# Half-chunk, two-slot staging of the second layer's base weight in the pair loop, with the order of work in each ACT and DVE step rearranged

A Trainium2 kernel in raw Bass, reviewed for correctness before it was run.

## The reference

~~~python
import numpy as np
import jax
import jax.numpy as jnp
def _softmax(x, axis=-1):
    return jax.nn.softmax(x, axis=axis)
def _gelu(x):
    return jax.nn.gelu(x, approximate=True)
def _silu(x):
    return jax.nn.silu(x)
def _sigmoid(x):
    return jax.nn.sigmoid(x)
def _layernorm(x, axis=-1, eps=1e-05):
    m = jnp.mean(x, axis=axis, keepdims=True)
    v = jnp.var(x, axis=axis, keepdims=True)
    return (x - m) / jnp.sqrt(v + eps)
def _scatter_add(tgt, idx, src, axis=0):
    return tgt.at[idx].add(src)
def _segment_sum(src, seg, n):
    return jax.ops.segment_sum(src, seg, n)
kernel_name = 'mk_adaln_ffn_d2_seqx_r4_892973'
def setup_inputs(seed: int=0):
    np.random.seed(seed)
    _w = jnp.asarray
    def _rec_inputs():
        import jax
        import jax.numpy as jnp
        _rk = jax.random.key(seed)
        x = -7.109e-05 + 0.9999 * jax.random.normal(jax.random.fold_in(_rk, 1), (64, 64, 1024), jnp.float32)
        _lenS = 64 - jax.random.randint(jax.random.fold_in(_rk, 7), (64,), 0, max(1, 64 // 4) + 1, jnp.int32)
        _lenS2 = 64 - jax.random.randint(jax.random.fold_in(_rk, 8), (64,), 0, max(1, 64 // 4) + 1, jnp.int32)
        itok_B_0_15 = jax.random.randint(jax.random.fold_in(_rk, 11), (64,), 0, 16, jnp.int32)
        itok_B_1_14 = jax.random.randint(jax.random.fold_in(_rk, 12), (64,), 1, 15, jnp.int32)
        return (x, itok_B_0_15, itok_B_1_14)
    x, itok_B_0_15, itok_B_1_14 = _rec_inputs()
    def _L0_cond_setup():
        import jax, jax.numpy as jnp
        import numpy as np
        B, C, T = (64, 64, 1024)
        S, D = (16, 64)
        key = jax.random.key(seed)
        k1, k2, k3 = jax.random.split(key, 3)
        x = jax.random.normal(k1, (B, C, T), dtype=jnp.float32)
        condition = jax.random.randint(k2, (B,), 0, S, dtype=jnp.int64)
        bound = float(np.sqrt(6.0 / C))
        weights = jax.random.uniform(k3, (S, C, D), dtype=jnp.float32, minval=-bound, maxval=bound)
        return {'x': x, 'condition': condition, 'weights': weights}
    _L0_cond_all = _L0_cond_setup()
    _L0_cond_in = {k: v for k, v in _L0_cond_all.items() if k in ('weights',)}
    del _L0_cond_all
    def _L0_ffn_setup():
        import jax, jax.numpy as jnp
        import numpy as np
        B_, S, D = (4, 1024, 1024)
        E, R, O = (8, 16, 1024)
        TOP_K = 2
        SCALING = 8.0 / R
        key = jax.random.key(seed)
        ks = jax.random.split(key, 5)
        x = jax.random.normal(ks[0], (B_, S, D), dtype=jnp.float32)
        router_w = jax.random.normal(ks[1], (E, D), dtype=jnp.float32) * (1.0 / np.sqrt(D))
        router_b = jax.random.normal(ks[2], (E,), dtype=jnp.float32) * 0.01
        A = jax.random.normal(ks[3], (E, R, D), dtype=jnp.float32) * (1.0 / np.sqrt(D))
        Bm = jax.random.normal(ks[4], (E, O, R), dtype=jnp.float32) * 0.02
        return {'x': x, 'router_w': router_w, 'router_b': router_b, 'A': A, 'Bm': Bm}
    _L0_ffn_all = _L0_ffn_setup()
    _L0_ffn_in = {k: v for k, v in _L0_ffn_all.items() if k in ('router_w', 'router_b', 'A', 'Bm')}
    del _L0_ffn_all
    def _L1_cond_setup():
        import jax, jax.numpy as jnp
        import numpy as np
        B, S, D_IN = (8, 512, 1024)
        A, D_OUT = (16, 1024)
        key = jax.random.key(seed)
        k1, k2, k3 = jax.random.split(key, 3)
        x = jax.random.normal(k1, (B, S, D_IN), dtype=jnp.float32)
        weight = jax.random.normal(k2, (A, D_OUT, D_IN), dtype=jnp.float32) * 0.02
        adapter_ids = jax.random.randint(k3, (B,), 0, A, dtype=jnp.int64)
        return {'x': x, 'weight': weight, 'adapter_ids': adapter_ids}
    _L1_cond_all = _L1_cond_setup()
    _L1_cond_in = {k: v for k, v in _L1_cond_all.items() if k in ('weight',)}
    del _L1_cond_all
    def _L1_ffn_setup():
        import jax, jax.numpy as jnp
        import numpy as np
        TOP_K = 2
        SCALING = 32.0 / 64.0
        key = jax.random.key(seed)
        ks = jax.random.split(key, 6)
        Bsz, S, Din, Dout, R, E = (4, 512, 1024, 1024, 64, 16)
        x = jax.random.normal(ks[0], (Bsz, S, Din), dtype=jnp.float32)
        base_w = jax.random.normal(ks[1], (Dout, Din), dtype=jnp.float32) * 0.02
        base_b = jax.random.normal(ks[2], (Dout,), dtype=jnp.float32) * 0.02
        A = jax.random.normal(ks[3], (R, Din), dtype=jnp.float32) * (1.0 / np.sqrt(Din))
        B = jax.random.normal(ks[4], (E, Dout, R), dtype=jnp.float32) * 0.02
        router_w = jax.random.normal(ks[5], (E, Din), dtype=jnp.float32) * 0.02
        return {'x': x, 'base_w': base_w, 'base_b': base_b, 'A': A, 'B': B, 'router_w': router_w}
    _L1_ffn_all = _L1_ffn_setup()
    _L1_ffn_in = {k: v for k, v in _L1_ffn_all.items() if k in ('base_w', 'base_b', 'A', 'B', 'router_w')}
    del _L1_ffn_all
    return {'x': x, 'itok_B_0_15': itok_B_0_15, 'itok_B_1_14': itok_B_1_14, 'L0_cond_weights': _L0_cond_in['weights'], 'L0_ffn_router_w': _L0_ffn_in['router_w'], 'L0_ffn_router_b': _L0_ffn_in['router_b'], 'L0_ffn_A': _L0_ffn_in['A'], 'L0_ffn_Bm': _L0_ffn_in['Bm'], 'L1_cond_weight': _L1_cond_in['weight'], 'L1_ffn_base_w': _L1_ffn_in['base_w'], 'L1_ffn_base_b': _L1_ffn_in['base_b'], 'L1_ffn_A': _L1_ffn_in['A'], 'L1_ffn_B': _L1_ffn_in['B'], 'L1_ffn_router_w': _L1_ffn_in['router_w']}
def reference(x, itok_B_0_15, itok_B_1_14, L0_cond_weights, L0_ffn_router_w, L0_ffn_router_b, L0_ffn_A, L0_ffn_Bm, L1_cond_weight, L1_ffn_base_w, L1_ffn_base_b, L1_ffn_A, L1_ffn_B, L1_ffn_router_w):
    import jax
    import jax.numpy as jnp
    def _L0_cond_ref(x, condition, weights):
        import jax, jax.numpy as jnp
        import numpy as np
        B, C, T = (64, 64, 1024)
        S, D = (16, 64)
        W = weights[condition]
        return jnp.einsum('bct,bcd->bdt', x, W)
    def _L0_ffn_ref(x, router_w, router_b, A, Bm):
        import jax, jax.numpy as jnp
        import numpy as np
        B_, S, D = (4, 1024, 1024)
        E, R, O = (8, 16, 1024)
        TOP_K = 2
        SCALING = 8.0 / R
        flat = x.reshape(-1, x.shape[-1])
        N = flat.shape[0]
        logits = flat @ router_w.T + router_b
        probs = jax.nn.softmax(logits, axis=-1)
        topv, topi = jax.lax.top_k(probs, TOP_K)
        gates = topv / jnp.sum(topv, axis=-1, keepdims=True)
        w = jnp.zeros((N, E), dtype=flat.dtype).at[jnp.arange(N)[:, None], topi].add(gates)
        h = jnp.einsum('nd,erd->ner', flat, A)
        hw = h * w[:, :, None]
        out = jnp.einsum('ner,eor->no', hw, Bm) * SCALING
        return out.reshape(*x.shape[:-1], O)
    def _L1_cond_ref(x, weight, adapter_ids):
        import jax, jax.numpy as jnp
        import numpy as np
        B, S, D_IN = (8, 512, 1024)
        A, D_OUT = (16, 1024)
        w = weight[adapter_ids]
        return jnp.einsum('bij,bkj->bik', x, w)
    def _L1_ffn_ref(x, base_w, base_b, A, B, router_w):
        import jax, jax.numpy as jnp
        import numpy as np
        TOP_K = 2
        SCALING = 32.0 / 64.0
        base_out = jnp.einsum('bsi,oi->bso', x, base_w) + base_b
        res_hidden = jnp.einsum('bsi,ri->bsr', x, A)
        logits = jnp.einsum('bsi,ei->bse', x, router_w)
        probs = jax.nn.softmax(logits, axis=-1)
        topw, topi = jax.lax.top_k(probs, TOP_K)
        topw = topw / (jnp.sum(topw, axis=-1, keepdims=True) + 1e-06)
        num_experts = B.shape[0]
        combine = jnp.sum(jax.nn.one_hot(topi, num_experts, dtype=x.dtype) * topw[..., None], axis=-2)
        delta = jnp.einsum('bse,bsr,eor->bso', combine, res_hidden, B)
        return base_out + delta * SCALING
    x = x + _L0_ffn_ref(_L0_cond_ref(x, itok_B_0_15, L0_cond_weights), L0_ffn_router_w, L0_ffn_router_b, L0_ffn_A, L0_ffn_Bm)
    x = x + _L1_ffn_ref(_L1_cond_ref(x, L1_cond_weight, itok_B_1_14), L1_ffn_base_w, L1_ffn_base_b, L1_ffn_A, L1_ffn_B, L1_ffn_router_w)
    return x
_drawn_inputs = setup_inputs
def setup_inputs(seed=0):
    import zlib
    import numpy as np
    out = dict(_drawn_inputs(seed))
    spreads = {}
    factors = {'L0_ffn_router_b': 64.0, 'L1_ffn_base_b': 3.013}
    for name, (base, spread) in spreads.items():
        noise = np.random.default_rng([zlib.crc32(name.encode()), seed]).standard_normal(out[name].shape)
        drawn = base * np.exp(spread * noise) if base else spread * noise
        out[name] = jnp.asarray(drawn.astype(out[name].dtype))
    for name, factor in factors.items():
        out[name] = (out[name] * factor).astype(out[name].dtype)
    return out
~~~

## The kernel before

This version passed the check below.

Parts that the change does not touch are left out, as marked.

~~~python
from contextlib import ExitStack
import concourse.bass as bass
from concourse import mybir
F32 = mybir.dt.float32
F32R = mybir.dt.float32r
I32 = mybir.dt.int32
ALU = mybir.AluOpType
ACT = mybir.ActivationFunctionType
AX = mybir.AxisListType
P = 128
NB, C, D = 64, 64, 1024
KC = D // P
NW = 16
E0, R0 = 8, 16
E1, R1 = 16, 64
Z0 = E0 + E0 * R0
Z1 = R1 + E1
Z2 = 2 * R1 + E1
GB = 4
GR = GB * C
GT = GR // P
NG = NB // GB
RING = 4
PAIRS_MAX = (NB + NW) // 2
SLOTS = 2 * PAIRS_MAX + 16
LATE = 6
DUMMY = NB
BIG = 3.0e38
NT = NB // 2
TOK = NB * C
NX = 2 * TOK // P + E1
FIRST = 8
MIXED = 5
KEPT = FIRST + MIXED
LAST = NT - KEPT
DRING = 4
FRING = 4
HRING = 8
T_LOAD, T_STORE, T_ADAPTER = 0, SLOTS, 2 * SLOTS
T_START = T_ADAPTER + NW + 1
T_ODD = T_START + NW + 2
T_USED = T_ODD + NW + 1
T_PLAN = T_USED + 1
T_ALONE = T_PLAN + NW + 1
T_BATCH = T_ALONE + SLOTS // 2
T_END = T_BATCH + NB
def finishes(i):
    direct = [KEPT + i - 1] if i else []
    away = [] if i == LAST else list(range(i * KEPT // LAST, (i + 1) * KEPT // LAST))
    return direct + away
ORDER = [t for i in range(LAST + 1) for t in finishes(i)]
def mixed(s):
    return [(FIRST + n // 16, n % 16) for n in range(s * MIXED * 16 // NX, (s + 1) * MIXED * 16 // NX)]
class Chain:
    def __init__(self, engine, sem, value=0):
        self.engine, self.sem, self.value = engine, sem, value
    def __call__(self, instruction):
        instruction.then_inc(self.sem, 1)
        self.value = self.value + 1
        self.engine.wait_ge(self.sem, self.value)
# ... lines 61 to 64 left out
def build(nc, xT, id0, id1, w0, p0T, rb0, b0T, w1T, baseT, q1T, bias1, out):
    acts = nc.dram_tensor("act_scratch", (2 * NB + SLOTS, P, KC * C), F32, kind="Internal").ap()
    x1s, yTs = acts[0:NB, :, :], acts[NB:2 * NB + SLOTS, :, :]
    rhs = nc.dram_tensor("rh_scratch", (NB + SLOTS, C, Z2), F32, kind="Internal").ap()
    dls = nc.dram_tensor("delta_scratch", (NX * P, D), F32, kind="Internal").ap()
    bas = nc.dram_tensor("base_scratch", (KEPT, P, D), F32, kind="Internal").ap()
    ctx = ExitStack()
    with ctx:
        def sem(name):
            return ctx.enter_context(nc.semaphore(name))
        def sb(stack, name, shape, dt=F32):
            return stack.enter_context(nc.sbuf_tensor(name, shape, dt))
# ... lines 77 to 100 left out
        with ExitStack() as s:
# ... lines 102 to 110 left out
            idx = sb(s, "idx", [P, 1280])
        base_hi = sb(ctx, "base_hi", [P, KC, D], F32R)
        base_lo = sb(ctx, "base_lo", [P, KC, D], F32R)
        with ExitStack() as s:
            hot_a = sb(s, "hot_a", [P, 2 * NT, NX], F32R)
# ... lines 116 to 118 left out
        with ExitStack() as s:
            x1t = [sb(s, f"x1t{i}", [P, 2, KC, C]) for i in range(FRING)]
            dl = [sb(s, f"dl{i}", [P, D]) for i in range(DRING)]
        raw = sb(ctx, "raw", [P, KC, D])
        xp_hi = sb(ctx, "xp_hi", [P, KC, P], F32R)
        xp_lo = sb(ctx, "xp_lo", [P, KC, P], F32R)
        xp = sb(ctx, "xp", [P, 2, 2, KC, C])
        with ExitStack() as s:
            x1g.append(sb(s, "x1g1", [P, GB, KC, C]))
        with ExitStack() as s:
            yp = sb(s, "yp", [P, D])
            yT = sb(s, "yT", [P, 2, KC, C])
        nat = [sb(ctx, f"nat{i}", [P, D]) for i in range(2)]
        with ExitStack() as s:
            b0_hi = sb(s, "b0_hi", [P, D], F32R)
            b0_lo = sb(s, "b0_lo", [P, D], F32R)
            h0_hi = sb(s, "h0_hi", [P, GR], F32R)
            h0_lo = sb(s, "h0_lo", [P, GR], F32R)
        with ExitStack() as s:
            yq_hi = sb(s, "yq_hi", [P, KC, P], F32R)
            yq_lo = sb(s, "yq_lo", [P, KC, P], F32R)
            rawb = sb(s, "rawb", [P, D])
            rhl = sb(s, "rhl", [P, Z2])
            rht = sb(s, "rht", [P, Z1])
            q2 = sb(s, "q2", [P, KC, 2 * Z1], F32R)
        with ExitStack() as s:
            lg = sb(s, "lg", [P, NT, E1])
            rt = sb(s, "rt", [P, 6, NT, E1])
            hot = sb(s, "hot", [P, NT, E1], F32R)
            hot_sum = sb(s, "hot_sum", [P, E1], F32R)
            etab_f = sb(s, "etab_f", [1, NX])
            rv = sb(s, "rv", [P, 9, NT])
            ev = sb(s, "ev", [P, 5, E1])
        with ExitStack() as s:
            hwn = [sb(s, f"hwn{i}", [P, Z2]) for i in range(HRING)]
            hwh = sb(s, "hwh", [P, 2, 2, P], F32R)
            hwl = sb(s, "hwl", [P, 2, 2, P], F32R)
        psum = ctx.enter_context(nc.psum_tensor("psum", [P, 8 * 512], F32))
        def bank(i, n=1):
            return psum[:, i * 512:(i + n) * 512]
        z_ps = bank(0)[:, 0:GT * Z0].rearrange("p (m z) -> p m z", m=GT)
        yz_ps = bank(1)[:, 0:GT * Z0].rearrange("p (m z) -> p m z", m=GT)
        h0T_ps = bank(2)[:, 0:GR]
# ... lines 162 to 197 left out
        w_lo_done = sem("w_lo_done")
        base_hi_done = sem("base_hi_done")
        base_lo_done = sem("base_lo_done")
        xp_in = sem("xp_in")
        xp_hi_done = sem("xp_hi_done")
# ... lines 203 to 214 left out
        rh_out = sem("rh_out")
        rawb_in = sem("rawb_in")
        lg_in = sem("lg_in")
        shift1 = sem("shift1")
# ... lines 219 to 308 left out
        def start_of(e, u):
            return e.value_load(table[0:1, bass.ds(T_START + u, 1)], min_val=0, max_val=PAIRS_MAX)
        def xp_of(j, total, ks, b=slice(0, 2)):
            return xp[:, bass.ds(slot_of(j, total), 1), b, ks, :].rearrange("p a b i c -> p (a b) i c")
        def alone(e, j):
            return e.value_load(table[0:1, bass.ds(T_ALONE + j, 1)], min_val=0, max_val=1)
        def slot_of(j, total):
            return (j + total) % 2
        def yps_of(j, total, h):
            return psum[:, bass.ds((slot_of(j, total) * 2 + 3 + h) * 512, 512)]
        def plan_of(e, u):
            w = e.value_load(table[0:1, bass.ds(T_PLAN + u, 1)], min_val=0, max_val=(1 << 14) - 1)
            first = nc.s_assert_within(w % 64, 0, PAIRS_MAX - 1)
            end = nc.s_assert_within((w // 64) % 64, 1, PAIRS_MAX)
            return first, end, end - 1 + w // 8192 * 64, end - (w // 4096) % 2
        @block.sync
        def _(sp):
            def load_x(g, slot):
                sp.dma_start(xg[slot][:, :, :], xT[bass.ds(g, 1), :, :, :].rearrange("g p i r -> p (g i) r")
                             ).then_inc(xg_in[slot], 16)
            sp.dma_start(p0[:, :, :], p0T).then_inc(p0_in, 16)
# ... lines 330 to 334 left out
            def store_x(g, slot):
                sp.wait_ge(x1_added, 4 * g + 4)
                sp.dma_start(x1s[bass.ds(g * GB, GB), :, :].rearrange("b p (i c) -> p b i c", c=C),
                             x1g[slot % 2][:, :, :, :]).then_inc(x1_out[slot % 2], 16)
            with sp.Fori(0, NG // RING - 1) as t:
# ... lines 340 to 347 left out
            sp.wait_ge(table_ready, 1)
            used = w_used(sp)
            total = start_of(sp, used)
            def load_pair(j):
                for h in range(2):
                    b = sp.value_load(table[0:1, bass.ds(T_LOAD + 2 * j + h, 1)], min_val=0, max_val=2 * NB + SLOTS - 1)
                    sp.dma_start(xp[:, bass.ds(slot_of(j, total), 1), h, :, :].rearrange("p a i c -> p (a i) c"),
                                 acts[bass.ds(b, 1), :, :].rearrange("b p (i c) -> p (b i) c", c=C)
                                 ).then_inc(xp_in, 16)
            def store_pair(j):
                home = [sp.value_load(table[0:1, bass.ds(T_STORE + 2 * j + h, 1)], min_val=0, max_val=NB + SLOTS - 1)
                        for h in range(2)]
                sp.wait_ge(yT_ready, 2 * j + 5)
                for h in range(2):
                    sp.dma_start(yTs[bass.ds(home[h], 1), :, :].rearrange("b p (i c) -> p (b i) c", c=C),
                                 yT[:, h, :, :]).then_inc(yT_out, 16)
                sp.wait_ge(rhl_ready, 2 * j + 5)
                for h in range(2):
                    sp.dma_start(rhs[bass.ds(home[h], 1), :, :].rearrange("b c z -> (b c) z"),
                                 rhl[h * C:(h + 1) * C, :]).then_inc(rh_out, 16)
            load_pair(1)
            sp.dma_start(rawb[:, :], baseT[0, :, :]).then_inc(rawb_in, 16)
            with sp.Fori(0, total) as j:
                sp.wait_ge(xp_lo_done, 2 * j + 2)
                sp.wait_ge(xp_in, (j + 1) * 32)
                sp.wait_ge(yT_out, j * 32 + 32)
                load_pair(j + 2)
                with sp.If(j < KC - 1):
                    chunk = baseT[bass.ds(nc.s_assert_within(j + 1, 1, KC - 1), 1), :, :].rearrange("a p d -> p (a d)")
                    sp.wait_ge(base_lo_done, j + 2)
                    sp.dma_start(rawb[:, :], chunk).then_inc(rawb_in, 16)
                store_pair(j)
            def load_y(t):
                sp.dma_start(xp[:, t % 2, :, :, :],
                             yTs[2 * t:2 * t + 2, :, :].rearrange("b p (i c) -> p b i c", c=C)
                             ).then_inc(yr_in[t % 2], 16)
            def keep(t):
                sp.wait_ge(kept_done, 2 * t + 2)
                sp.dma_start(bas[t, :, :], nat[t % 2][:, :]).then_inc(kept_out[t % 2], 16)
            sp.wait_ge(rh_out, total * 32 + 64)
            sp.dma_start(lg[:, :, :], rhs[0:NB, :, 2 * R1:Z2].rearrange("(t h) c z -> (h c) t z", h=2)
                         ).then_inc(lg_in, 16)
            sp.wait_ge(yT_out, total * 32 + 64)
            sp.wait_ge(xp_lo_done, total * 2 + 2)
            load_y(2)
            for t in range(FIRST):
                if t > 0:
                    sp.wait_ge(yl_done, 4 * t)
                    load_y(t + 2)
                keep(t)
            def batch_of(t, h):
                return sp.value_load(table[0:1, T_BATCH + 2 * t + h:T_BATCH + 2 * t + h + 1], min_val=0, max_val=NB - 1)
            def load_x1(f):
# ... lines 401 to 403 left out
                for h in range(2):
                    sp.dma_start(x1t[f % FRING][:, h, :, :],
                                 x1s[bass.ds(batch_of(t, h), 1), :, :].rearrange("b p (i c) -> p (b i) c", c=C)
                                 ).then_inc(x1t_in[f % FRING], 16)
            for s in range(NX):
# ... lines 409 to 429 left out
            def store_out(f):
                t = ORDER[f]
                sp.wait_ge(out_ready, 2 * f + 2)
                for h in range(2):
                    sp.dma_start(out[bass.ds(batch_of(t, h), 1), :, :].rearrange("b p (i c) -> p (b i) c", c=C),
                                 x1t[f % FRING][:, h, :, :]).then_inc(out_stored[f % FRING], 16)
            for f in range(FRING):
# ... lines 437 to 452 left out
        def _(pool):
# ... lines 454 to 462 left out
            pool.memset(x1g[0][0:1, 0, 0, 8:9], 0.0).then_inc(rhl_ready, 1)
            pool.memset(x1g[0][0:1, 0, 0, 9:10], 0.0).then_inc(base_lo_done, 1)
            for s in range(2):
                pool.memset(x1g[s][0:1, 0, 0, 0:1], 0.0).then_inc(x1_out[s], 16)
# ... lines 467 to 478 left out
            def w0_block(g, slot):
                for m in range(GT):
                    for h in range(2):
                        a = pool.value_load(ids0[0:1, bass.ds(g * GB + m * 2 + h, 1)], min_val=0, max_val=NW - 1)
                        last = pool.tensor_copy(w0blk[slot][h * C:(h + 1) * C, m, h * C:(h + 1) * C],
                                                w0tab[h * C:(h + 1) * C, bass.ds(a * C, C)])
                        last.then_inc(blk_ready, 1)
            def w0_blocks(t):
# ... lines 487 to 495 left out
            for i in range(KC):
                pool.dma_start(raw[:, i, :], w1T[bass.ds(a0, 1), i, :, :].rearrange("a p k -> p (a k)")
                             ).then_inc(raw_in[i], 16)
            with pool.Fori(RING // 2 + 1, NG // 2) as t:
                w0_blocks(t)
            used = w_used(pool)
            with pool.Fori(1, used + 1) as u:
                a = pool.value_load(table[0:1, bass.ds(T_ADAPTER + u, 1)], min_val=0, max_val=NW)
                for i in range(KC):
                    pool.wait_ge(w_lo_done, u * KC - KC + i + 1)
                    pool.dma_start(raw[:, i, :], w1T[bass.ds(a, 1), i, :, :].rearrange("a p k -> p (a k)")
                                   ).then_inc(raw_in[i], 16)
            pool.wait_ge(rows_done, 1)
            for s in range(NX):
                if s >= HRING:
                    pool.wait_ge(hwT_done, (s - HRING) // 2 + 1)
                pool.indirect_dma_start(
                    hwn[s % HRING][:, :], None, rhs[0:NB, :, :].rearrange("b c z -> (b c) z"),
                    bass.IndirectOffsetOnAxis(ap=rows[:, s:s + 1], axis=0)).then_inc(hwn_in[s % HRING], 16)
            for a in range(DRING):
                pool.wait_ge(dl_out[a], 16 * ((NX + DRING - 1 - a) // DRING))
            for f in range(NT):
# ... lines 518 to 520 left out
                for k, g in enumerate((ga, gb)):
                    pool.indirect_dma_start(
                        g[f % FRING][:, :], None, dls[:, :],
                        bass.IndirectOffsetOnAxis(ap=slots[:, k * NT + t:k * NT + t + 1], axis=0)
                    ).then_inc(g_in[f % FRING], 16)
        @block.scalar
        def _(act):
# ... lines 528 to 534 left out
            def w_high(i, n_in):
                act.wait_ge(raw_in[i], n_in)
                act.activation(w_hi[:, i, :], raw[:, i, :], ACT.Copy).then_inc(w_hi_done, 1)
            def z_copy(g):
                act.wait_ge(z_done, g + 1)
                act.activation(zsb[:, :, :], z_ps, ACT.Copy).then_inc(z_copied, 1)
            def group0(g, last=False):
                act.wait_ge(shift0, g + 1)
                act.activation(sm[:, 1, :, :], sm[:, 0, :, :], ACT.Exp).then_inc(exp0, 1)
                act.wait_ge(h0T_done, g + 1)
                act.activation(h0_hi[:, :], h0T_ps, ACT.Copy).then_inc(h0_hi_done, 1)
                if not last:
                    z_copy(g + 1)
            z_copy(0)
            act.wait_ge(const_in, 16 * 4)
            act.activation(b0_hi[:, :], b0raw[:, :], ACT.Copy).then_inc(const_split_hi, 1)
            act.activation(q2[:, :, 0:Z1], q1raw[:, :, :], ACT.Copy).then_inc(const_split_hi, 1)
            with act.Fori(0, NG - RING) as g:
                group0(g)
            for s in range(RING):
                for i in (2 * s, 2 * s + 1):
                    w_high(i, 16)
                group0(NG - RING + s, last=s == RING - 1)
            def x_high(j, half):
                ks = slice(half * KC // 2, (half + 1) * KC // 2)
                if isinstance(j, int):
# ... lines 561 to 563 left out
                act.activation(xp_hi[:, ks, :].rearrange("p i (b c) -> p b i c", b=2), xp_of(j, total, ks),
                               ACT.Copy).then_inc(xp_hi_done, 1)
            def y_copy(j, alone):
                act.wait_ge(yT_done, 2 * j + 2)
                if alone:
                    for h in range(2):
                        last = act.activation(yp[0:C, h * 512:(h + 1) * 512], yps_of(j, total, h)[C:P, :], ACT.Copy)
                    last.then_inc(yp_act, 1)
                else:
                    act.activation(yp[:, 0:512], yps_of(j, total, 0), ACT.Copy).then_inc(yp_act, 1)
            def y_turned(v, half):
                ks = slice(half * KC // 2, (half + 1) * KC // 2)
                src = bank(half)
                act.wait_ge(yT_done, 2 * v + half + 1)
                if half == 0:
                    act.wait_ge(rh_done, v + 1)
                act.activation(yq_hi[:, ks, :], src.rearrange("p (i r) -> p i r", r=P), ACT.Copy
                               ).then_inc(yq_hi_done, 1)
                if half == 0:
                    act.wait_ge(yT_out, 32 * v + 32)
                act.activation(yT[:, :, ks, :].rearrange("p b i c -> p i b c"),
                               src.rearrange("p (i b c) -> p i b c", b=2, c=C), ACT.Copy).then_inc(yT_ready, 1)
            def base_high(j):
                with act.If(j < KC):
                    chunk = base_hi[:, bass.ds(nc.s_assert_within(j, 0, KC - 1), 1), :].rearrange("p a d -> p (a d)")
                    act.wait_ge(rawb_in, 16 * j + 16)
                    act.activation(chunk, rawb[:, :], ACT.Copy).then_inc(base_hi_done, 1)
            def rh_part(v):
                act.wait_ge(rh_done, v + 2)
                act.wait_ge(rhl_ready, 2 * v + 1)
                act.activation(rht[:, :], rh_ps[:, Z1:2 * Z1], ACT.Copy).then_inc(rht_ready, 1)
            def step(j, lone, u_next=None):
                def w_chunks(chunks):
                    if u_next is not None:
                        for i in chunks:
                            act.wait_ge(mm_done, KC * j + i + 1)
                            act.wait_ge(raw_in[i], 16 * u_next + 16)
                            act.activation(w_hi[:, i, :], raw[:, i, :], ACT.Copy).then_inc(w_hi_done, 1)
                w_chunks(range(2))
                y_turned(j, 0)
                y_turned(j, 1)
                w_chunks(range(2, KC // 2))
                base_high(j)
                act.wait_ge(mm_done, KC * j + KC // 2)
                x_high(j + 1, 0)
                w_chunks(range(KC // 2, LATE))
                rh_part(j)
                act.wait_ge(mm_done, KC * j + KC)
                x_high(j + 1, 1)
                with act.If(j == lone):
                    y_copy(j, True)
                with act.Else():
                    y_copy(j, False)
                w_chunks(range(LATE, KC))
            act.wait_ge(table_ready, 1)
            act.wait_ge(const_split, 2)
            used = w_used(act)
            total = start_of(act, used)
            for h in range(2):
                b = act.value_load(table[0:1, T_LOAD + h:T_LOAD + h + 1], min_val=0, max_val=NB - 1)
                for s in range(2):
                    act.wait_ge(x1_out[s], (b // (2 * GB)) * 16 + 32)
                act.dma_start(xp[:, bass.ds(slot_of(0, total), 1), h, :, :].rearrange("p a i c -> p (a i) c"), x1s[bass.ds(b, 1), :, :].rearrange("b p (i c) -> p (b i) c", c=C)
                              ).then_inc(xp_first, 16)
            x_high(0, 0)
            x_high(0, 1)
            for s in range(2):
                act.wait_ge(x1_out[s], 16 + 16 * (NG // 2))
            with act.Fori(0, used) as u:
                first, end, edge, lone = plan_of(act, u)
                with act.Fori(first, end) as j:
                    with act.If(j == edge):
                        step(j, lone, u + 1)
                    with act.Else():
                        step(j, lone)
            y_turned(total, 0)
            y_turned(total, 1)
            def y_high(t, q):
# ... lines 642 to 647 left out
                ks = slice(2 * q, 2 * q + 2)
                act.activation(xp_hi[:, ks, :].rearrange("p i (b c) -> p b i c", b=2), xp[:, t % 2, :, ks, :], ACT.Copy
                               ).then_inc(yh_done, 1)
            def keep(t):
# ... lines 652 to 654 left out
                for h in range(2):
                    act.activation(nat[t % 2][:, h * 512:(h + 1) * 512], bank(3 + 2 * (t % 2) + h), ACT.Copy
                                   ).then_inc(kept_done, 1)
            def expert_high(i):
                act.wait_ge(raw_in[i], used * 16 + 16)
                for h in range(2):
                    ps, e = slice(h * R1, (h + 1) * R1), 2 * i + h
                    act.activation(experts[ps, e * D:(e + 1) * D], raw[ps, i, :], ACT.Copy).then_inc(exp_hi_done, 1)
            def hw_high(m):
                act.wait_ge(hwT_done, m + 1)
                if m >= 2:
                    act.wait_ge(x_done, 4 * m - 4)
                act.activation(hwh[:, m % 2, :, :], hwT_ps(m), ACT.Copy).then_inc(hwh_done, 1)
            act.wait_ge(mm_done, total * KC)
            expert_high(0)
# ... lines 670 to 688 left out
            for s in range(NX):
                act.wait_ge(x_done, 2 * s + 2)
                if s >= DRING:
                    act.wait_ge(dl_out[s % DRING], 16 * (s // DRING))
                act.activation(dl[s % DRING][:, 512:1024], bank(1), ACT.Copy).then_inc(dl_act, 1)
                if s % 2 == 0 and s + 2 < NX:
                    hw_high(s // 2 + 1)
# ... lines 696 to 717 left out
        def _(dve):
# ... lines 719 to 776 left out
            def index_4():
# ... lines 778 to 793 left out
                link(ts(total_f, rows_f[:, T_ODD - 1:T_ODD], 2.0, None, ALU.mult))
                link(ts(slot_iota, iota_f[0:1, 0:SLOTS], total_f, None, ALU.subtract))
                link(ts(m_f[0:1, :], slot_iota, 0.0, None, ALU.is_ge))
                link(ts(slot_iota, slot_iota, float(NB), None, ALU.add))
# ... lines 798 to 800 left out
            def second_layer_constants():
# ... lines 802 to 806 left out
                link(dve.tensor_copy(before[:, :], xp[:, 0, 1, 0:2, :].rearrange("p i c -> p (i c)")))
                tt(q2[:, :, Z1:2 * Z1], q1raw[:, :, :], q2[:, :, 0:Z1].bitcast(F32), ALU.subtract
                   ).then_inc(const_split, 1)
            def gates(link, n, desc, shift_sem, exp_sem, turn, eps):
                T = sm[:, :, :, 0:n]
                mx, k1, k2, m2, s, r, zz = (sv[:, i, :] for i in range(7))
                lg, sh, e, oh1, sh2, c, oh2, em, w = (T[:, i] for i in (2, 0, 1, 3, 4, 5, 6, 7, 8))
                link(dve.reduce_max(mx, lg, AX.X))
                tt(sh, lg, bcast(mx, 2, n), ALU.subtract).then_inc(shift_sem, 1)
                dve.wait_ge(shift_sem, turn)
                link(dve.scalar_tensor_tensor(out=c, in0=sh, scalar=0.0, in1=desc[:, :, :], op0=ALU.is_equal, op1=ALU.mult))
# ... lines 818 to 846 left out
            def hidden_low(g):
                dve.wait_ge(h0_hi_done, g + 1)
                tt(h0_lo[:, :], h0T_ps, h0_hi[:, :].bitcast(F32), ALU.subtract).then_inc(h0_lo_done, 1)
            def add_x(g, slot, part):
                if part == 0:
                    dve.wait_ge(x1_out[slot % 2], (g - slot % 2) * 8 + 16)
                for q in (2 * part, 2 * part + 1):
                    dve.wait_ge(o_done, 4 * g + q + 1)
                    ks = slice(2 * q, 2 * q + 2)
# ... lines 856 to 868 left out
            dve.wait_ge(const_split_hi, 1)
            tt(b0_lo[:, :], b0raw[:, :], b0_hi[:, :].bitcast(F32), ALU.subtract).then_inc(const_split, 1)
            hidden_low(0)
            for s, more in enumerate((index_1, index_2, index_3, index_4)):
# ... lines 873 to 879 left out
            def w_low(n, i):
                dve.wait_ge(w_hi_done, n * KC + i + 1)
                tt(w_lo[:, i, :], raw[:, i, :], w_hi[:, i, :].bitcast(F32), ALU.subtract).then_inc(w_lo_done, 1)
            for s in range(RING - 1):
                step0(NG - RING + s, s)
                for i in (2 * s, 2 * s + 1):
                    w_low(0, i)
            for part in range(2):
                add_x(NG - 1, RING - 1, part)
            for i in range(2 * RING - 2, KC):
                w_low(0, i)
            def x_low(j, half, one):
                ks = slice(half * KC // 2, (half + 1) * KC // 2)
                with dve.If(one > 0):
                    dve.wait_ge(xp_hi_done, 2 * j + half + 1)
                    tt(xp_hi[:, ks, C:P], xp_of(j, total, ks, slice(0, 1)).rearrange("p b i c -> p (b i) c"),
                       xp_hi[:, ks, 0:C].bitcast(F32),
                       ALU.subtract).then_inc(xp_lo_done, 1)
                with dve.Else():
                    dve.wait_ge(xp_hi_done, 2 * j + half + 1)
                    tt(xp_lo[:, ks, :].rearrange("p i (b c) -> p b i c", b=2), xp_of(j, total, ks),
                       xp_hi[:, ks, :].bitcast(F32).rearrange("p i (b c) -> p b i c", b=2), ALU.subtract
                       ).then_inc(xp_lo_done, 1)
            def y_copy(j, alone):
                if alone:
                    dve.wait_ge(yp_act, j + 2)
                    for h in range(2):
                        hs = slice(h * 512, (h + 1) * 512)
                        last = tt(yp[0:C, hs], yps_of(j, total, h)[0:C, :], yp[0:C, hs], ALU.add)
                    last.then_inc(yp_dve, 1)
                else:
                    dve.wait_ge(mm_done, KC * j + KC)
                    dve.wait_ge(yT_done, 2 * j + 2)
                    dve.tensor_copy(yp[:, 512:1024], yps_of(j, total, 1)).then_inc(yp_dve, 1)
            def y_turned(v, half):
                ks = slice(half * KC // 2, (half + 1) * KC // 2)
                dve.wait_ge(yT_ready, 2 * v + half + 2)
                tt(yq_lo[:, ks, :], bank(half).rearrange("p (i r) -> p i r", r=P), yq_hi[:, ks, :].bitcast(F32),
                   ALU.subtract).then_inc(yq_lo_done, 1)
            def base_low(j):
                with dve.If(j < KC):
                    i = bass.ds(nc.s_assert_within(j, 0, KC - 1), 1)
                    dve.wait_ge(base_hi_done, j + 1)
                    tt(base_lo[:, i, :].rearrange("p a d -> p (a d)"), rawb[:, :],
                       base_hi[:, i, :].rearrange("p a d -> p (a d)").bitcast(F32), ALU.subtract
                       ).then_inc(base_lo_done, 1)
            def rh_sum(v):
                dve.wait_ge(rht_ready, v + 1)
                dve.wait_ge(rh_out, 32 * v + 32)
                tt(rhl[:, 0:2 * R1].rearrange("p (a r) -> p a r", a=2), bcast(rh_ps[:, 0:R1], 1, 2),
                   bcast(rht[:, 0:R1], 1, 2), ALU.add).then_inc(rhl_ready, 1)
                tt(rhl[:, 2 * R1:Z2], rh_ps[:, R1:Z1], rht[:, R1:Z1], ALU.add).then_inc(rhl_ready, 1)
            def step(j, lone, u_next=None):
                def low_chunks(chunks):
                    if u_next is not None:
                        for i in chunks:
                            w_low(u_next, i)
                low_chunks(range(2))
                y_turned(j, 0)
                y_turned(j, 1)
                low_chunks(range(2, KC // 2))
                base_low(j)
                one = alone(dve, j + 1)
                x_low(j + 1, 0, one)
                low_chunks(range(KC // 2, LATE))
                rh_sum(j)
                x_low(j + 1, 1, one)
                with dve.If(j == lone):
                    y_copy(j, True)
                with dve.Else():
                    y_copy(j, False)
                low_chunks(range(LATE, KC))
            dve.wait_ge(table_ready, 1)
            used = w_used(dve)
            total = start_of(dve, used)
            one = alone(dve, 0)
            x_low(0, 0, one)
            x_low(0, 1, one)
            for s in range(2):
                dve.wait_ge(x1_out[s], 16 + 16 * (NG // 2))
            with dve.Fori(0, used) as u:
                first, end, edge, lone = plan_of(dve, u)
                with dve.Fori(first, end) as j:
                    with dve.If(j == edge):
                        step(j, lone, u + 1)
                    with dve.Else():
                        step(j, lone)
            y_turned(total, 0)
            y_turned(total, 1)
            def y_low(t, q):
                dve.wait_ge(yh_done, 4 * t - 3 + q)
                ks = slice(2 * q, 2 * q + 2)
                tt(xp_lo[:, ks, :].rearrange("p i (b c) -> p b i c", b=2), xp[:, t % 2, :, ks, :],
                   xp_hi[:, ks, :].bitcast(F32).rearrange("p i (b c) -> p b i c", b=2), ALU.subtract
                   ).then_inc(yl_done, 1)
            def expert_low(i):
                for h in range(2):
                    ps, other, e = slice(h * R1, (h + 1) * R1), slice((1 - h) * R1, (2 - h) * R1), 2 * i + h
                    dve.wait_ge(exp_hi_done, e + 1)
                    tt(experts[other, e * D:(e + 1) * D], raw[ps, i, :], experts[ps, e * D:(e + 1) * D].bitcast(F32),
                       ALU.subtract).then_inc(exp_lo_done, 1)
            rl = Chain(dve, route_chain)
            sh, ex, tmp, oh1, sh2, oh2 = (rt[:, i, :, :] for i in range(6))
# ... lines 983 to 986 left out
            def choose_first():
                dve.wait_ge(lg_in, 16)
                rl(dve.reduce_max(mx, lg[:, :, :], AX.X))
                tt(sh, lg[:, :, :], bcast(mx, 2, E1), ALU.subtract).then_inc(shift1, 1)
                dve.wait_ge(shift1, 1)
                rl(dve.scalar_tensor_tensor(out=tmp, in0=sh, scalar=0.0, in1=rank, op0=ALU.is_equal, op1=ALU.mult))
# ... lines 993 to 1056 left out
            def hw_low(m):
                dve.wait_ge(hwh_done, m + 1)
                tt(hwl[:, m % 2, :, :], hwT_ps(m), hwh[:, m % 2, :, :].bitcast(F32), ALU.subtract
                   ).then_inc(hwl_done, 1)
            expert_low(0)
# ... lines 1062 to 1148 left out
        def _(pe):
# ... lines 1150 to 1261 left out
                                                 w_hi[:, i, hs], w_lo[:, i, hs], i == 0, i == KC - 1)
                        else:
                            mm(yps, xp_hi[:, i, :], w_hi[:, i, hs], start=i == 0, stop=False,
                               skip_group_check=True)
                            last = mm(yps, xp_hi[:, i, :], w_lo[:, i, hs], start=False, stop=i == KC - 1,
                                      skip_group_check=True)
                    last.then_inc(mm_done, 1)
                    if i == 1:
                        turn(j)
                    if i == 5:
                        rh_of(j)
            pe.wait_ge(const_split, 2)
            used = w_used(pe)
            total = start_of(pe, used)
            with pe.Fori(0, used) as u:
                first, end, _edge, lone = plan_of(pe, u)
                with pe.Fori(first, end) as j:
                    with pe.If(j == lone):
                        y_of_pair(j, u * KC, False)
                    with pe.Else():
                        y_of_pair(j, u * KC, True)
            pe.wait_ge(base_lo_done, KC + 1)
            def base_part(t, n):
                k, h = n // 2, n % 2
                if n == 0 and t >= 2:
                    if t - 2 < KEPT:
                        pe.wait_ge(kept_done, 2 * t - 2)
                    else:
                        pe.wait_ge(base_taken, 2 * (t - 2 - KEPT) + 2)
                if t == 0:
                    if n % 8 == 0:
                        pe.wait_ge(xp_lo_done, total * 2 + n // 8 + 1)
                elif n % 4 == 0:
                    pe.wait_ge(yl_done, 4 * t - 3 + n // 4)
                hs = slice(h * 512, (h + 1) * 512)
                last = split_product(bank(3 + 2 * (t % 2) + h), xp_hi[:, k, :], xp_lo[:, k, :],
                                     base_hi[:, k, hs], base_lo[:, k, hs], k == 0, k == KC - 1)
                if n % 4 == 3:
                    last.then_inc(y_used, 1)
            def rank_sums():
                pe.wait_ge(hot_ready, 1)
                mm(bank(0), before[:, :], hot[:, :, :].rearrange("p t e -> p (t e)"), start=True, stop=False,
                   skip_group_check=True)
# ... lines 1305 to 1325 left out
            def expert(s):
                e = pe.value_load(etab[0:1, s:s + 1], min_val=0, max_val=E1 - 1)
                pe.wait_ge(hwl_done, s // 2 + 1)
                for h in range(2):
                    if s > 0:
                        pe.wait_ge(dl_act if h else dl_dve, s)
                    m = experts[:, bass.ds(e * D + h * 512, 512)]
                    mm(bank(h), hwh[:, s // 2 % 2, s % 2, :], m, start=True, stop=False, skip_group_check=True)
                    mm(bank(h), hwl[:, s // 2 % 2, s % 2, :], m, start=False, stop=True, skip_group_check=True
# ... lines 1335 to 1373 left out
def kernel(**inputs):
# ... lines 1375 to 1381 left out
    arrays = {
# ... lines 1383 to 1389 left out
        "w1T": np.concatenate([adapters, experts_b]).reshape(NW + 1, KC, P, D),
        "baseT": a["L1_ffn_base_w"].T.reshape(KC, P, D),
        "q1T": chunked(np.concatenate([a["L1_ffn_A"], a["L1_ffn_router_w"]]).T),
        "bias1": a["L1_ffn_base_b"].reshape(KC, P).T,
# ... lines 1394 to 1396 left out
    for name, array in arrays.items():
        array = np.ascontiguousarray(array)
        feeds[name] = array
        args.append(nc.dram_tensor(name, array.shape, mybir.dt.from_np(array.dtype), kind="ExternalInput").ap())
    out = nc.dram_tensor("out", (NB, P, KC * C), F32, kind="ExternalOutput").ap()
# ... lines 1402 to 1405 left out
~~~

## The change

The base weight is split into high and low float32r parts while the adapter pairs run. This version spreads that split over 16 half-chunks (`PARTS = 2 * KC`) instead of 8 whole chunks, and turns `rawb` into two slots so that the load of one half overlaps the split of the other. The smaller split moves to the end of each step, and `y_copy` now runs before the second half of the next pair's `x_high` / `x_low`, so that work the tensor engine waits for is issued sooner. The tensor engine's wait before the base product is raised to `PARTS + 1`.

~~~diff
--- before.py
+++ after.py
@@ -35,8 +35,10 @@
 LAST = NT - KEPT
 DRING = 4
 FRING = 4
 HRING = 8
+HALF = D // 2
+PARTS = 2 * KC
 T_LOAD, T_STORE, T_ADAPTER = 0, SLOTS, 2 * SLOTS
 T_START = T_ADAPTER + NW + 1
 T_ODD = T_START + NW + 2
 T_USED = T_ODD + NW + 1
@@ -136,9 +138,9 @@
             h0_lo = sb(s, "h0_lo", [P, GR], F32R)
         with ExitStack() as s:
             yq_hi = sb(s, "yq_hi", [P, KC, P], F32R)
             yq_lo = sb(s, "yq_lo", [P, KC, P], F32R)
-            rawb = sb(s, "rawb", [P, D])
+            rawb = sb(s, "rawb", [P, 2, HALF])
             rhl = sb(s, "rhl", [P, Z2])
             rht = sb(s, "rht", [P, Z1])
             q2 = sb(s, "q2", [P, KC, 2 * Z1], F32R)
         with ExitStack() as s:
@@ -365,18 +367,21 @@
                 for h in range(2):
                     sp.dma_start(rhs[bass.ds(home[h], 1), :, :].rearrange("b c z -> (b c) z"),
                                  rhl[h * C:(h + 1) * C, :]).then_inc(rh_out, 16)
             load_pair(1)
-            sp.dma_start(rawb[:, :], baseT[0, :, :]).then_inc(rawb_in, 16)
+            for n in range(2):
+                sp.dma_start(rawb[:, n, :], baseT[0, :, n * HALF:(n + 1) * HALF]).then_inc(rawb_in, 16)
             with sp.Fori(0, total) as j:
                 sp.wait_ge(xp_lo_done, 2 * j + 2)
                 sp.wait_ge(xp_in, (j + 1) * 32)
                 sp.wait_ge(yT_out, j * 32 + 32)
                 load_pair(j + 2)
-                with sp.If(j < KC - 1):
-                    chunk = baseT[bass.ds(nc.s_assert_within(j + 1, 1, KC - 1), 1), :, :].rearrange("a p d -> p (a d)")
+                with sp.If(j < PARTS - 2):
+                    n = nc.s_assert_within(j, 0, PARTS - 3)
+                    part = baseT[bass.ds(n // 2 + 1, 1), :, bass.ds(n % 2 * HALF, HALF)].rearrange("a p d -> p (a d)")
+                    home = rawb[:, bass.ds(n % 2, 1), :].rearrange("p a d -> p (a d)")
                     sp.wait_ge(base_lo_done, j + 2)
-                    sp.dma_start(rawb[:, :], chunk).then_inc(rawb_in, 16)
+                    sp.dma_start(home, part).then_inc(rawb_in, 16)
                 store_pair(j)
             def load_y(t):
                 sp.dma_start(xp[:, t % 2, :, :, :],
                              yTs[2 * t:2 * t + 2, :, :].rearrange("b p (i c) -> p b i c", c=C)
@@ -583,12 +588,14 @@
                     act.wait_ge(yT_out, 32 * v + 32)
                 act.activation(yT[:, :, ks, :].rearrange("p b i c -> p i b c"),
                                src.rearrange("p (i b c) -> p i b c", b=2, c=C), ACT.Copy).then_inc(yT_ready, 1)
             def base_high(j):
-                with act.If(j < KC):
-                    chunk = base_hi[:, bass.ds(nc.s_assert_within(j, 0, KC - 1), 1), :].rearrange("p a d -> p (a d)")
+                with act.If(j < PARTS):
+                    n = nc.s_assert_within(j, 0, PARTS - 1)
+                    part = base_hi[:, :, :].rearrange("p k d -> p (k d)")[:, bass.ds(n * HALF, HALF)]
+                    home = rawb[:, bass.ds(n % 2, 1), :].rearrange("p a d -> p (a d)")
                     act.wait_ge(rawb_in, 16 * j + 16)
-                    act.activation(chunk, rawb[:, :], ACT.Copy).then_inc(base_hi_done, 1)
+                    act.activation(part, home, ACT.Copy).then_inc(base_hi_done, 1)
             def rh_part(v):
                 act.wait_ge(rh_done, v + 2)
                 act.wait_ge(rhl_ready, 2 * v + 1)
                 act.activation(rht[:, :], rh_ps[:, Z1:2 * Z1], ACT.Copy).then_inc(rht_ready, 1)
@@ -602,20 +609,20 @@
                 w_chunks(range(2))
                 y_turned(j, 0)
                 y_turned(j, 1)
                 w_chunks(range(2, KC // 2))
-                base_high(j)
                 act.wait_ge(mm_done, KC * j + KC // 2)
                 x_high(j + 1, 0)
                 w_chunks(range(KC // 2, LATE))
                 rh_part(j)
                 act.wait_ge(mm_done, KC * j + KC)
-                x_high(j + 1, 1)
                 with act.If(j == lone):
                     y_copy(j, True)
                 with act.Else():
                     y_copy(j, False)
+                x_high(j + 1, 1)
                 w_chunks(range(LATE, KC))
+                base_high(j)
             act.wait_ge(table_ready, 1)
             act.wait_ge(const_split, 2)
             used = w_used(act)
             total = start_of(act, used)
@@ -916,14 +923,15 @@
                 dve.wait_ge(yT_ready, 2 * v + half + 2)
                 tt(yq_lo[:, ks, :], bank(half).rearrange("p (i r) -> p i r", r=P), yq_hi[:, ks, :].bitcast(F32),
                    ALU.subtract).then_inc(yq_lo_done, 1)
             def base_low(j):
-                with dve.If(j < KC):
-                    i = bass.ds(nc.s_assert_within(j, 0, KC - 1), 1)
+                with dve.If(j < PARTS):
+                    n = nc.s_assert_within(j, 0, PARTS - 1)
+                    low, high = (b[:, :, :].rearrange("p k d -> p (k d)")[:, bass.ds(n * HALF, HALF)]
+                                 for b in (base_lo, base_hi))
+                    home = rawb[:, bass.ds(n % 2, 1), :].rearrange("p a d -> p (a d)")
                     dve.wait_ge(base_hi_done, j + 1)
-                    tt(base_lo[:, i, :].rearrange("p a d -> p (a d)"), rawb[:, :],
-                       base_hi[:, i, :].rearrange("p a d -> p (a d)").bitcast(F32), ALU.subtract
-                       ).then_inc(base_lo_done, 1)
+                    tt(low, home, high.bitcast(F32), ALU.subtract).then_inc(base_lo_done, 1)
             def rh_sum(v):
                 dve.wait_ge(rht_ready, v + 1)
                 dve.wait_ge(rh_out, 32 * v + 32)
                 tt(rhl[:, 0:2 * R1].rearrange("p (a r) -> p a r", a=2), bcast(rh_ps[:, 0:R1], 1, 2),
@@ -937,19 +945,19 @@
                 low_chunks(range(2))
                 y_turned(j, 0)
                 y_turned(j, 1)
                 low_chunks(range(2, KC // 2))
-                base_low(j)
                 one = alone(dve, j + 1)
                 x_low(j + 1, 0, one)
                 low_chunks(range(KC // 2, LATE))
                 rh_sum(j)
-                x_low(j + 1, 1, one)
                 with dve.If(j == lone):
                     y_copy(j, True)
                 with dve.Else():
                     y_copy(j, False)
+                x_low(j + 1, 1, one)
                 low_chunks(range(LATE, KC))
+                base_low(j)
             dve.wait_ge(table_ready, 1)
             used = w_used(dve)
             total = start_of(dve, used)
             one = alone(dve, 0)
@@ -1279,9 +1287,9 @@
                     with pe.If(j == lone):
                         y_of_pair(j, u * KC, False)
                     with pe.Else():
                         y_of_pair(j, u * KC, True)
-            pe.wait_ge(base_lo_done, KC + 1)
+            pe.wait_ge(base_lo_done, PARTS + 1)
             def base_part(t, n):
                 k, h = n // 2, n % 2
                 if n == 0 and t >= 2:
                     if t - 2 < KEPT:
~~~

## The check

The check is the build for the chip, then a run in the instruction-level simulator with its race detector on. The run must end, and the outputs must be finite and agree with the reference within bounds. The ways it can end:

A. it passes
B. a data race: two accesses to the same memory (SBUF, PSUM or DRAM) that nothing orders, a PSUM bank conflict among them
C. a semaphore race: a wait that different increments can meet, or an increment or clear that is not ordered with a wait and can change what the wait sees
D. deadlock or hang: instructions wait on each other for ever, whether the build finds the cycle, the simulator stops, or the run times out
E. NaN or inf turns up in an output or on the way
F. wrong values: finite, but they differ from the reference by more than the check allows
G. a read of memory that was never written or still holds another tile's data, or an access out of bounds
H. the build refuses the kernel: no space, an operand or instruction that the hardware rules do not allow, or a check of the builder such as low-precision accumulation
I. the chip stops the program with an error

## The review, before the run

**Indices: safe.** SP preloads parts 0 and 1. Trip j (0 to 13) loads part j+2 from chunk `n // 2 + 1`, half `n % 2`, into slot `n % 2`. Since (j+2)//2 = j//2+1 and (j+2)%2 = j%2, parts 2 to 15 follow. The last is chunk 7, columns 512 to 1023, in bounds. ACT and DVE address `base_hi` / `base_lo` flat at n*512, which matches chunk n//2, half n%2.

**Coverage: safe.** `total` is at least 32 because 64 batches form pairs, so all 16 parts run. `base_lo_done` starts at 1 from the pool memset and ends at 17, which meets `pe.wait_ge(base_lo_done, PARTS + 1)`.

**Slot reuse: safe.** Part j+2 overwrites part j's slot after `sp.wait_ge(base_lo_done, j + 2)`, meaning `base_low(j)` is done. `base_low(j)` itself waits for `base_high(j)`, so both readers are finished.

**Deadlock: none found.** SP trip j now waits for the end of DVE step j. That step needs `rh_out` ≥ 32j+32, pair j+1 and part j. All were issued in earlier trips or before the loop. `store_pair(j)` already waits for step j+1, so SP is not held longer than before.

**Reordered steps: safe.** `y_copy(j)` waits only on `yT_done`, `mm_done` or `yp_act`, none of which needs `x_high(j+1, 1)`. `xp_hi` is still overwritten after `mm_done` ≥ KC*j+KC. Each semaphore's increments keep their order.

**Space and aliasing: safe.** `rawb` keeps its 4 KiB per partition. Its first loads stay behind SP's waits on `x1_out` for all groups, and the last use is step 15 of at least 32. That is long before the routing tensors reuse the region.

**Numerics and uninitialised reads.** The arithmetic is the same split, only in halves. No new unwritten region is read if the loads are properly awaited.

**Least trusted: `rawb_in`.** It is still one semaphore, but two loads can now be in flight on it. Before the change, chunk j+1 was issued only after `base_low(j)`, so chunk j's 16 increments had all arrived.

Now the preload issues parts 0 and 1 back to back, each with `.then_inc(rawb_in, 16)`. ACT's `act.wait_ge(rawb_in, 16 * j + 16)` at j=0 asks for 16 out of a possible 32. Ten increments from part 0 and six from part 1 meet it while slot 0 is incomplete.

The Trainium skill, "DMA: Bandwidth & Descriptors", says a DMA's increments come from engines that finish independently. It warns that two DMAs in flight on one semaphore can satisfy a wait meant for the first, and asks for one semaphore per in-flight slot. Issuing both from SP does not order their completion.

In the steady state, too, two loads can be in flight on `rawb_in`. When SP issues part j+2, `base_lo_done` ≥ j+2 proves only that parts 0 to j landed. Part j+1, issued one trip earlier, may still be in flight. The wait on `xp_in` does not cover part j+1, and nothing on SP waits on `rawb_in`.

The surrounding code avoids this everywhere it is visible. `sp.wait_ge(xp_in, (j + 1) * 32)` precedes `load_pair(j + 2)` although the slot does not need it. `x1_out`, `yr_in`, `kept_out`, `x1t_in` and `raw_in` have one semaphore per slot.

The race detector should object to ACT's wait on `rawb_in`. It could instead report the resulting unordered read of `rawb` as a data race. If it assumed completion in queue order, the run would pass.

Chances: A 13%, B 9%, C 71%, D 2%, E 0.5%, F 1%, G 1%, H 2%, I 0.5%.

Forecast: C

## The result

The version failed with a semaphore race.

~~~text
SemaphoreRace: Activation (I-14298) waits for semaphore $160 rawb_in >= 16, which can be met by SP (I-221) (incremented it to 16) and also by SP (I-222) (incremented it to 32): on hardware the wait may pass after either.
~~~

## The repair

A later version passed the same check. Against the failing version:

~~~diff
--- before.py
+++ after.py
@@ -362,30 +362,30 @@
                 sp.wait_ge(yT_ready, 2 * j + 5)
                 for h in range(2):
                     sp.dma_start(yTs[bass.ds(home[h], 1), :, :].rearrange("b p (i c) -> p (b i) c", c=C),
                                  yT[:, h, :, :]).then_inc(yT_out, 16)
                 sp.wait_ge(rhl_ready, 2 * j + 5)
                 for h in range(2):
                     sp.dma_start(rhs[bass.ds(home[h], 1), :, :].rearrange("b c z -> (b c) z"),
                                  rhl[h * C:(h + 1) * C, :]).then_inc(rh_out, 16)
             load_pair(1)
-            for n in range(2):
-                sp.dma_start(rawb[:, n, :], baseT[0, :, n * HALF:(n + 1) * HALF]).then_inc(rawb_in, 16)
+            sp.dma_start(rawb[:, 0, :], baseT[0, :, 0:HALF]).then_inc(rawb_in, 16)
             with sp.Fori(0, total) as j:
                 sp.wait_ge(xp_lo_done, 2 * j + 2)
                 sp.wait_ge(xp_in, (j + 1) * 32)
                 sp.wait_ge(yT_out, j * 32 + 32)
                 load_pair(j + 2)
-                with sp.If(j < PARTS - 2):
-                    n = nc.s_assert_within(j, 0, PARTS - 3)
-                    part = baseT[bass.ds(n // 2 + 1, 1), :, bass.ds(n % 2 * HALF, HALF)].rearrange("a p d -> p (a d)")
+                with sp.If(j < PARTS - 1):
+                    n = nc.s_assert_within(j + 1, 1, PARTS - 1)
+                    part = baseT[bass.ds(n // 2, 1), :, bass.ds(n % 2 * HALF, HALF)].rearrange("a p d -> p (a d)")
                     home = rawb[:, bass.ds(n % 2, 1), :].rearrange("p a d -> p (a d)")
-                    sp.wait_ge(base_lo_done, j + 2)
+                    sp.wait_ge(rawb_in, j * 16 + 16)
+                    sp.wait_ge(base_lo_done, j + 1)
                     sp.dma_start(home, part).then_inc(rawb_in, 16)
                 store_pair(j)
             def load_y(t):
                 sp.dma_start(xp[:, t % 2, :, :, :],
                              yTs[2 * t:2 * t + 2, :, :].rearrange("b p (i c) -> p b i c", c=C)
                              ).then_inc(yr_in[t % 2], 16)
             def keep(t):
                 sp.wait_ge(kept_done, 2 * t + 2)
                 sp.dma_start(bas[t, :, :], nat[t % 2][:, :]).then_inc(kept_out[t % 2], 16)
~~~

## Which parts matter

Each of these was run through the same check:

- only the part of the repair at lines 371 to 372 (from `for n in range(2):`) of the failing version: read memory that it had not written, or went out of bounds ("RuntimeError: Attempt to read data for sbuf tensor rawb (id: 80) accessed memory that's uninitialized")
- only the part of the repair at lines 378 to 382 (from `with sp.If(j < PARTS - 2):`) of the failing version: failed with a semaphore race ("SemaphoreRace: SP (I-311) waits for semaphore $160 rawb_in >= 16, which can be met by SP (I-221) (incremented it to 16) and also by SP (I-222) (incremented it to 32): on hardware the wait may pass after either.")

## Why

**The fault.** `rawb_in` became a semaphore with two loads in flight. Before the loop, the failing version issues two DMAs with nothing between them: `for n in range(2):` and `sp.dma_start(rawb[:, n, :], baseT[0, :, n * HALF:(n + 1) * HALF]).then_inc(rawb_in, 16)`. They raise the semaphore to 32 in total. ACT waits in `base_high` with `act.wait_ge(rawb_in, 16 * j + 16)`.

The tool names a wait for 16. Since 16 * j + 16 = 16 only for j = 0, this is the wait for part 0. It also names two SP increments, to 16 and to 32, which fit the two preloads. Each DMA adds its 16 in pieces as separate engines finish, so a value of 16 may be ten pieces of part 0 and six of part 1. ACT may then read slot 0 before it is complete.

The version before had one load outstanding at a time. It issued chunk j+1 after `sp.wait_ge(base_lo_done, j + 2)`. That means `base_low(j)` was done, so chunk j had landed.

Inside the failing loop, too, two loads can be in flight on `rawb_in`. Trip j issues part j+2 after the same wait. Even if ACT's earlier waits were sound, that wait would prove only that parts 0 to j have landed; it says nothing of part j+1. This is read from the code. The reported message is about the preloads, and no run isolates the loop.

**The repair.** It has two pieces, and the runs show that both are needed.

- The preload issues part 0 only.
- Trip j loads part j+1 instead of j+2, behind `sp.wait_ge(rawb_in, j * 16 + 16)`. At that point only parts 0 to j have been issued, at most 16(j+1) increments. The wait is therefore met only when all of them have landed.

The slot is also free. Part j+1 goes to the slot of part j-1. `sp.wait_ge(base_lo_done, j + 1)` means `base_low(j-1)` is done, because the count starts at 1 from the pool memset. The bound `PARTS - 1` gives trips 0 to 14, which load parts 1 to 15.

With the first piece alone, the loop still loads part j+2, so part 1 is never loaded. Trip 0 puts part 2 in slot 0 and brings `rawb_in` to 32. ACT's wait for part 1 passes and slot 1 is read unwritten, which fits the tool's uninitialised read of `rawb`.

With the second piece alone, both preloads are still in flight. SP's own new wait for 16, in trip 0, meets the same ambiguity.

**Cure or silence.** It is a cure: the next load is issued only once the threshold of the previous one has been reached. Part j+1 can still load while part j is split, so two slots keep their use.

The reordered ACT and DVE steps, the flat half-chunk addressing and `pe.wait_ge(base_lo_done, PARTS + 1)` are unchanged in the version that passed, so none of them needed repair. One `rawb_in` semaphore per slot, keeping two loads in flight, should also work (not run).

## On a chip

Yes, it could do harm: the Trainium skill, "DMA: Bandwidth & Descriptors", reports stale partitions observed on trn2 when two DMAs in flight shared one semaphore, and here ACT could take stale bytes of `rawb` into `base_hi`. How often the timing of this kernel would expose it is not shown; ACT first splits a part at the end of step 0, by which time the preloads may already have landed.

## The review in hindsight

The review was right in both cause and letter. The deciding step was to ask what the old wait had guaranteed: "Before the change, chunk j+1 was issued only after `base_low(j)`, so chunk j's 16 increments had all arrived." It then put numbers on the new state: "Ten increments from part 0 and six from part 1 meet it while slot 0 is incomplete." The tool named exactly that wait at 16 and two SP increments, to 16 and 32.

It treated slot reuse and load completion as separate questions, so the correct `base_lo_done` wait did not hide the missing order on `rawb_in`. It also carried the argument into the loop, where the repair made its second edit. The runs show that edit to be necessary, though no run isolates the loop. One phrase is too strong: with ACT's wait ambiguous at j = 0, `base_lo_done` ≥ 2 does not strictly prove that part 0 landed. The forecast does not rest on it.

## What to carry to other kernels

When a single staging buffer becomes two slots, count how many DMAs can now be in flight on its semaphore as well as checking that each slot is free. A threshold that counts the loads up to a given one shows that load complete only if no load beyond that count can be issued on the semaphore before the threshold is reached. Either wait for the earlier load before issuing the next, as the passing version does, or give each in-flight slot its own semaphore, as the Trainium skill's DMA page advises. When the prefetch distance changes, change preload and loop together: either half alone failed here.
